# A change to a kernel

A Trainium2 kernel in raw Bass. Each change is traced through the code before it is run; then its result is given, and at the end why.

## The inputs

From the reference program:

~~~python
kernel_name = 'mk_adj_preln_d2_adj_r2_da2dc6'
_drawn_inputs = setup_inputs
def setup_inputs(seed: int=0):
    np.random.seed(seed)
    _w = jnp.asarray
    def _rec_inputs():
        import jax
        import jax.numpy as jnp
        _gk = jax.random.key(seed)
        x = -0.0002037 + 1 * jax.random.normal(jax.random.fold_in(_gk, 1), (5000, 128), jnp.float32)
        _a = jax.random.bernoulli(jax.random.fold_in(_gk, 2), 0.0004, (5000, 5000))
        _a = jnp.logical_or(_a, jnp.swapaxes(_a, -1, -2))
        _a = jnp.logical_or(_a, jnp.eye(5000, dtype=bool))
        _af = _a.astype(jnp.float32)
        adj = _af
        return (x, adj)
    x, adj = _rec_inputs()
    def _L0_gnn_setup():
        import jax, jax.numpy as jnp
        import numpy as np
        N = 5000
        F = 128
        C = 16
        AL = 0.1
        EPS = 1e-12
        key = jax.random.key(seed)
        k1, k2, k3, k4 = jax.random.split(key, 4)
        A = (jax.random.uniform(k1, (N, N)) > 0.99).astype(jnp.float32)
        x = jax.random.normal(k2, (N, F), dtype=jnp.float32)
        h0 = jax.random.normal(k3, (N, F), dtype=jnp.float32)
        labels = jax.random.randint(k4, (N,), 0, C)
        y = jax.nn.one_hot(labels, C, dtype=jnp.float32)
        return {'input': x, 'A': A, 'h0': h0, 'y': y}
    _L0_gnn_all = _L0_gnn_setup()
    _L0_gnn_in = {k: v for k, v in _L0_gnn_all.items() if k in ('h0', 'y')}
    del _L0_gnn_all
    def _L1_gnn_setup():
        import jax, jax.numpy as jnp
        import numpy as np
        N = 5000
        NFEAT = 128
        NHID = 128
        key = jax.random.key(seed)
        k1, k2, k3, k4 = jax.random.split(key, 4)
        x = jax.random.normal(k1, (N, NFEAT), dtype=jnp.float32)
        adj = jax.random.uniform(k2, (N, N), dtype=jnp.float32)
        stdv = 1.0 / np.sqrt(NHID)
        weight = jax.random.uniform(k3, (2 * NFEAT, NHID), dtype=jnp.float32, minval=-stdv, maxval=stdv)
        bias = jax.random.uniform(k4, (NHID,), dtype=jnp.float32, minval=-stdv, maxval=stdv)
        return {'x': x, 'adj': adj, 'weight': weight, 'bias': bias}
    _L1_gnn_all = _L1_gnn_setup()
    _L1_gnn_in = {k: v for k, v in _L1_gnn_all.items() if k in ('weight', 'bias')}
    del _L1_gnn_all
    return {'x': x, 'adj': adj, 'L0_gnn_h0': _L0_gnn_in['h0'], 'L0_gnn_y': _L0_gnn_in['y'], 'L1_gnn_weight': _L1_gnn_in['weight'], 'L1_gnn_bias': _L1_gnn_in['bias']}
def setup_inputs(seed=0):
    import zlib
    import numpy as np
    out = dict(_drawn_inputs(seed))
    spreads = {}
    factors = {'L1_gnn_bias': 3.172}
    for name, (base, spread) in spreads.items():
        noise = np.random.default_rng([zlib.crc32(name.encode()), seed]).standard_normal(out[name].shape)
        drawn = base * np.exp(spread * noise) if base else spread * noise
        out[name] = jnp.asarray(drawn.astype(out[name].dtype))
    for name, factor in factors.items():
        out[name] = (out[name] * factor).astype(out[name].dtype)
    return out
~~~

## The kernel

This version passes the check below. Parts that the changes do not touch are left out, as marked.

~~~python
from contextlib import ExitStack
# ... lines 2 to 13 stand in the diff
    FULL = N // P
    REST = N - FULL * P
    TILES = FULL + 1
    GROUP = 4
    GROUPS = TILES // GROUP
    SLOTS = 2
    def rows(k):
        return P if k < FULL else REST
    ctx = ExitStack()
    with ctx:
        def sb(name, shape):
            return ctx.enter_context(nc.sbuf_tensor("g_" + name, shape, F32))
        def bank(name):
            return ctx.enter_context(nc.psum_tensor("g_" + name, [P, GROUP * P], F32))
        def sem(name):
            return ctx.enter_context(nc.semaphore("g_" + name))
        raw = sb("raw", [P, N])
        nodes = sb("nodes", [P, TILES, F])
        start = sb("start", [P, TILES, F])
        hidden = sb("hidden", [P, TILES, F])
        labels = sb("labels", [P, TILES, C])
        labels_t = sb("labels_t", [C, TILES * P])
        adj_t = sb("adj_t", [P, SLOTS, GROUP * P])
        masked = sb("masked", [P, SLOTS, GROUP * P])
        absolute = sb("absolute", [P, SLOTS, GROUP * P])
        stats = sb("stats", [P, TILES, 6])
        mean = sb("mean", [P, TILES])
        variance = sb("variance", [P, TILES])
        apart = sb("apart", [P, TILES])
        spread = sb("spread", [P, TILES])
        inverse = sb("inverse", [P, TILES])
        l1_norm = sb("l1_norm", [P, 1])
        l1_inverse = sb("l1_inverse", [P, 1])
        scaled = sb("scaled", [P, F])
        own = sb("own", [P, F])
        own_t = sb("own_t", [F, P])
        support_t = sb("support_t", [F, P])
        w = sb("w", [F, 2, F])
        b_row = sb("b_row", [1, F])
        ones = sb("ones", [P, P])
        ident = sb("ident", [P, P])
        eps = sb("eps", [P, 1])
        adj_ps = [bank(f"adj_ps{i}") for i in range(SLOTS)]
        mask_ps = [bank(f"mask_ps{i}") for i in range(SLOTS)]
        sum_ps = bank("sum_ps")
# ... lines 59 to 61 left out
        constants = sem("constants")
        loaded = sem("loaded")
        raw_loaded = sem("raw_loaded")
        label_turned = sem("label_turned")
        label_copied = sem("label_copied")
        turned = sem("turned")
        ready = sem("ready")
        summed = sem("summed")
        tile_summed = sem("tile_summed")
        tile_done = sem("tile_done")
        vector_steps = sem("vector_steps")
# ... lines 73 to 76 left out
        product = sem("product")
        result_ready = sem("result_ready")
        stored = sem("stored")
# ... lines 80 to 84 left out
        def by_tile(ap):
            return ap[0:FULL * P, :].rearrange("(t p) f -> p t f", p=P)
        with nc.Block() as block:
            @block.gpsimd
            def _(pool):
                with guard(pool):
                    nc.gpsimd.memset(ones[:], 1.0).then_inc(constants, 1)
                    nc.gpsimd.memset(eps[:], LN_EPS).then_inc(constants, 1)
                    nc.gpsimd.memset(stats[:], 1.0).then_inc(constants, 1)
                    nc.gpsimd.memset(labels_t[:], 0.0).then_inc(constants, 1)
                    pool.wait_ge(constants, 4)
                    nc.gpsimd.affine_select(out=ident[:], in_=ones[:], compare_op=ALU.is_equal, fill=0.0,
                                            base=0, pattern=[[-1, P]], channel_multiplier=1).then_inc(constants, 1)
# ... lines 98 to 106 left out
                        def load(t, n):
                            sp.wait_ge(turned, (t + layer * TILES) * GROUPS + 1)
                            sp.dma_start(raw[0:n, :], adj[bass.ds(t * P, n), :]).then_inc(raw_loaded, 16)
# ... lines 110 to 178 left out
            def _(act):
                with guard(act):
                    act.wait_ge(constants, 5)
                    for layer in range(2):
                        act.wait_ge(moments_ready, layer + 1)
                        nc.scalar.activation(spread[:], variance[:], ACT.Sqrt,
                                             bias=eps[:]).then_inc(spread_ready, 1)
            @block.vector
            def _(v):
                with guard(v):
# ... lines 189 to 194 left out
                            def link(instruction):
                                step[0] += 1
                                instruction.then_inc(vector_steps, 1)
                                v.wait_ge(vector_steps, t * per_tile[0] + (before + step[0]))
# ... lines 199 to 201 left out
                            def link(instruction):
                                step[0] += 1
                                instruction.then_inc(vector_steps, 1)
                                v.wait_ge(vector_steps, before + step[0])
# ... lines 206 to 213 left out
                        def link(instruction):
                            done[0] += 1
                            instruction.then_inc(vector_steps, 1)
                            v.wait_ge(vector_steps, done[0])
# ... lines 218 to 244 left out
                    for g in range(GROUPS):
                        v.wait_ge(label_turned, g + 1)
                        cols = sum(rows(g * GROUP + b) for b in range(GROUP))
                        nc.vector.tensor_copy(labels_t[:, g * GROUP * P:g * GROUP * P + cols],
                                              adj_ps[g % SLOTS][0:C, 0:cols]).then_inc(label_copied, 1)
                    v.sem_inc(ready, SLOTS)
                    v.sem_inc(tile_done, 1)
                    for layer in range(2):
                        def tile(t, n, link):
                            at = t + layer * TILES
                            if layer == 1:
                                nc.vector.tensor_copy(own[0:n, :], hidden[0:n, t, :]).then_inc(operands_ready, 1)
                            for g in range(GROUPS):
                                v.wait_ge(turned, at * GROUPS + (g + 2))
                                v.wait_ge(summed, at * GROUPS + (g + 1))
                                whole = g < GROUPS - 1
                                def each(f):
                                    blocks = range(GROUP)
                                    if whole and n == P:
                                        return f(P, slice(0, GROUP * P))
                                    for b in blocks:
                                        last = f(rows(g * GROUP + b), slice(b * P, b * P + n))
                                    return last
                                s = g % SLOTS
                                last = each(lambda r, c: nc.vector.tensor_copy(adj_t[0:r, s, c], adj_ps[s][0:r, c]))
                                if layer == 0:
# ... lines 271 to 273 left out
                                    last = each(lambda r, c: nc.vector.scalar_tensor_tensor(
                                        out=absolute[0:r, s, c], in0=masked[0:r, s, c], scalar=-1.0,
                                        in1=masked[0:r, s, c], op0=ALU.mult, op1=ALU.max))
                                last.then_inc(ready, 1)
                            v.wait_ge(summed, at * GROUPS + (GROUPS + SLOTS))
                            if layer == 0:
                                link(nc.vector.tensor_scalar(l1_norm[0:n, :], l1_ps[0:n, 0:1], L1_EPS, None, ALU.max))
                                link(nc.vector.reciprocal(l1_inverse[0:n, :], l1_norm[0:n, :]))
                                link(nc.vector.tensor_scalar(scaled[0:n, :], sum_ps[0:n, 0:F], l1_inverse[0:n, :],
                                                             1.0 - ALPHA, ALU.mult, ALU.mult))
                                link(nc.vector.tensor_tensor(nodes[0:n, t, :], nodes[0:n, t, :], scaled[0:n, :],
                                                             ALU.add))
                                nc.vector.scalar_tensor_tensor(out=nodes[0:n, t, :], in0=start[0:n, t, :],
                                                               scalar=ALPHA, in1=nodes[0:n, t, :], op0=ALU.mult,
                                                               op1=ALU.add).then_inc(tile_done, 1)
                                v.wait_ge(tile_done, at + 2)
                            else:
                                v.wait_ge(tile_summed, t + 1)
                                link(nc.vector.tensor_copy(own_t[:, 0:n], own_ps[:, 0:n]))
                                nc.vector.tensor_copy(support_t[:, 0:n], sum_ps[0:F, 0:n]).then_inc(operands_ready, 1)
                                v.wait_ge(product, t + 1)
                                nc.vector.scalar_tensor_tensor(out=nodes[0:n, t, :], in0=out_ps[0:n, 0:F], scalar=0.0,
                                                               in1=nodes[0:n, t, :], op0=ALU.max,
                                                               op1=ALU.add).then_inc(result_ready, 1)
                                v.wait_ge(result_ready, t + 1)
                                v.sem_inc(tile_done, 1)
                        looped(tile)
# ... lines 301 to 312 stand in the diff
    import concourse.bacc as _bacc
    from concourse import mybir as _mybir
    from concourse.bass_utils import run_bass_kernel_spmd as _run
    nc = _bacc.Bacc("TRN2", target_bir_lowering=False, num_devices=1)
    arrays, args = {}, []
    for name in _INS:
        a = _np.ascontiguousarray(inputs[name])
        arrays[f"in_{name}"] = a
        args.append(nc.dram_tensor(f"in_{name}", a.shape, _mybir.dt.from_np(a.dtype), kind="ExternalInput").ap())
    out = nc.dram_tensor("out", inputs["x"].shape, _mybir.dt.float32, kind="ExternalOutput").ap()
    program(nc, *args, out)
    r = _run(nc, [arrays], core_ids=[0])
    return r.results[0]["out"]
~~~

## The check

Each version is built for the chip and then run in the instruction-level simulator with its race detector on. The run must end, and the outputs must be finite and agree with the reference within bounds. A version can fail by a data race, a semaphore race, a deadlock, NaN or inf, wrong values, a read of memory that it has not written, or a refusal by the build. The simulator fills memory that was never written with NaN and refuses most reads of bytes that still belong to an earlier tile. The race detector takes semaphore waits and drains, with what follows from them, as order. Queue order serves between TensorE's matmuls and transposes, except in the row-tile case below; on another engine it does not order a compute instruction's write after an earlier compute instruction's read, whatever the distance. It also counts as data races, when nothing orders them, two engines on one PSUM bank and 32-partition quadrant, reads included; two matmuls from different row tiles of one tiling mode into one bank and quadrant; and two Pool instructions in which different Q7 cores both read or both write the same 16 partitions, the cores being counted from each operand's start partition. A wait on an engine's compute instruction covers its earlier compute instructions. Most reads of SBUF or PSUM bytes last written under another tensor's name are refused, padding included.

## Change 1, to the kernel above

~~~diff
--- before.py
+++ after.py
@@ -2,12 +2,664 @@
 import concourse.bass as bass
 from concourse import mybir
 F32 = mybir.dt.float32
+F16 = mybir.dt.float16
+BF16 = mybir.dt.bfloat16
+F8 = mybir.dt.float8e4
+U8 = mybir.dt.uint8
+U32 = mybir.dt.uint32
+I32 = mybir.dt.int32
 ALU = mybir.AluOpType
 ACT = mybir.ActivationFunctionType
+AX = mybir.AxisListType
 P = 128
 LN_EPS = 1e-5
 L1_EPS = 1e-12
 ALPHA = 0.1
+def binary_path(nc, x, adj, h0, y, weight, bias, out, unfit):
+    N, F = x.shape
+    C = y.shape[1]
+    FULL = N // P
+    REST = N - FULL * P
+    TILES = FULL + 1
+    SIDE = 4
+    WIDE = SIDE * P
+    STRIPS = TILES // SIDE
+    LAST = STRIPS - 1
+    CHUNK = 8
+    CHUNKS = TILES // CHUNK
+    BANKS = 4
+    MASKS = 4
+    SLOTS = 8
+    LAG = 3
+    SUM = 2 * F + 1
+    SCALE = 4096.0
+    OTHER = 2.0 ** -12
+    ROUND = 1.5 * 2.0 ** 23
+    KEPT = 3
+    def nodes_of(t):
+        return P if t < FULL else REST
+    def parts(s):
+        return [nodes_of(SIDE * s + a) if isinstance(s, int) else P for a in range(SIDE)]
+    def wide(s):
+        return sum(parts(s))
+    ctx = ExitStack()
+    with ctx:
+        def sb(name, shape, dt=F32):
+            return ctx.enter_context(nc.sbuf_tensor(name, shape, dt))
+        def bank(name):
+            return ctx.enter_context(nc.psum_tensor(name, [P, WIDE], F32))
+        def sem(name):
+            return ctx.enter_context(nc.semaphore(name))
+        raw = sb("raw", [P, CHUNKS, SIDE, CHUNK * P])
+        first = sb("first", [P, TILES, SUM], F16)
+        second = sb("second", [P, TILES, 2 * F], F16)
+        nodes = sb("nodes", [P, TILES, F])
+        kept = sb("kept", [P, TILES, WIDE], F8)
+        label_row = sb("label_row", [P, TILES * P], BF16)
+        mask = sb("mask", [P, MASKS, WIDE], BF16)
+        masked = sb("masked", [P, SLOTS, WIDE], F8)
+        sums = sb("sums", [P, SIDE, SUM])
+        labels = sb("labels", [P, TILES, C])
+        hot = sb("hot", [P, TILES, C])
+        classes = sb("classes", [P, C])
+        label = sb("label", [P, TILES])
+        diagonal = sb("diagonal", [P, 2, WIDE], BF16)
+        stats = sb("stats", [P, TILES, 6])
+        mean = sb("mean", [P, TILES])
+        variance = sb("variance", [P, TILES])
+        apart = sb("apart", [P, TILES])
+        spread = sb("spread", [P, TILES])
+        inverse = sb("inverse", [P, TILES])
+        scaled = sb("scaled", [P, 2, WIDE])
+        norm = sb("norm", [P, SIDE])
+        some = sb("some", [P, TILES])
+        equal = sb("equal", [P, TILES])
+        some_all = sb("some_all", [P, STRIPS, TILES])
+        equal_all = sb("equal_all", [P, STRIPS, TILES])
+        ident = sb("ident", [P, P])
+        ones = sb("ones", [P, P])
+        ones16 = sb("ones16", [P, P], BF16)
+        w = sb("w", [F, 2, F])
+        b_all = sb("b_all", [P, F])
+        eps = sb("eps", [P, 1])
+        bad = sb("bad", [P, 4])
+        real = sb("real", [P, 1])
+        kept_dram = nc.dram_tensor("kept_dram", [STRIPS, P, TILES, WIDE], U8, kind="Internal").ap()
+        h0_stage = second[:, :, :].bitcast(F32)
+        spare = raw[:, :, :, :].rearrange("p c a f -> p (c a f)")[:, KEPT * TILES * WIDE // 4:]
+        own, own_t, support_t, partial, result = (spare[:, k * WIDE:(k + 1) * WIDE] for k in range(5))
+        inner, outer = (spare[:, k * WIDE:k * WIDE + STRIPS * TILES] for k in (5, 6))
+        kept_slots = raw[:, :, :, :].rearrange("p c a f -> p (c a f)").bitcast(F8)
+        def kept_slot(k):
+            return kept_slots[:, k * TILES * WIDE:(k + 1) * TILES * WIDE].rearrange("p (t i) -> p t i", i=WIDE)
+        turn_ps = [bank(f"turn_ps{i}") for i in range(BANKS)]
+        sum_ps = [bank(f"sum_ps{i}") for i in range(SIDE)]
+        constants = sem("constants")
+        CONSTANTS = 15
+        y_loaded = sem("y_loaded")
+        x_loaded = sem("x_loaded")
+        h0_loaded = sem("h0_loaded")
+        w_loaded = sem("w_loaded")
+        raw_in = [sem(f"raw_in{c}") for c in range(CHUNKS)]
+        spilled = [sem(f"spilled{c}") for c in range(CHUNKS)]
+        kept_in = [sem(f"kept_in{k}") for k in range(KEPT)]
+        labelled = sem("labelled")
+        diagonals = sem("diagonals")
+        spread_out = sem("spread_out")
+        label_rows = sem("label_rows")
+        moments = sem("moments")
+        varied = sem("varied")
+        rooted = sem("rooted")
+        inverted = sem("inverted")
+        centred = sem("centred")
+        rectified = sem("rectified")
+        high_ready = sem("high_ready")
+        split = sem("split")
+        joined = sem("joined")
+        turned = sem("turned")
+        kept_ready = sem("kept_ready")
+        mask_made = sem("mask_made")
+        masked_ready = sem("masked_ready")
+        summed = sem("summed")
+        counted = sem("counted")
+        sums_copied = sem("sums_copied")
+        norm_ready = sem("norm_ready")
+        x1_ready = sem("x1_ready")
+        vector_steps = sem("vector_steps")
+        pool_steps = sem("pool_steps")
+        own_joined = sem("own_joined")
+        own_turned = sem("own_turned")
+        operands = sem("operands")
+        supported = sem("supported")
+        product = sem("product")
+        result_ready = sem("result_ready")
+        stored = sem("stored")
+        pool_counts = sem("pool_counts")
+        product_read = sem("product_read")
+        added = sem("added")
+        passed = {e: sem(f"passed_{e}") for e in ("sp", "pe", "act", "v", "pool")}
+        bad_ready = sem("bad_ready")
+        bad_summed = sem("bad_summed")
+        verdict = sem("verdict")
+        def by_tile(ap):
+            return ap[0:FULL * P, :].rearrange("(t p) f -> p t f", p=P)
+        def over_strips(eng, body, stop=LAST):
+            body(0)
+            with eng.Fori(1, stop) as s:
+                body(s)
+            for s in range(stop, STRIPS):
+                body(s)
+        def over_strips2(eng, body, after_first=None):
+            body(LAST, 0, 0, SIDE - 1)
+            if after_first:
+                after_first()
+            with eng.Fori(0, LAST // KEPT) as r:
+                for k in range(KEPT):
+                    body(r * KEPT + k, r * KEPT + (k + 1), r, k)
+        def first_of(s):
+            return isinstance(s, int) and s == 0
+        def pieces(s, exact):
+            if exact and isinstance(s, int) and s == LAST:
+                return [(P, slice(SIDE * s, FULL), 0, SIDE - 1), (REST, slice(FULL, TILES), SIDE - 1, 1)]
+            return [(P, bass.ds(s * SIDE, SIDE), 0, SIDE)]
+        def combine(vector, link, k):
+            a, m, u, st = apart[:, 0:k], mean[:, 0:k], variance[:, 0:k], stats[:, 0:k, :]
+            link(vector.tensor_tensor(a, st[:, :, 1], st[:, :, 4], ALU.subtract))
+            link(vector.tensor_tensor(m, st[:, :, 1], st[:, :, 4], ALU.add))
+            link(vector.tensor_scalar(m, m, 0.5, None, ALU.mult))
+            link(vector.tensor_tensor(u, st[:, :, 2], st[:, :, 5], ALU.add))
+            link(vector.tensor_tensor(a, a, a, ALU.mult))
+            link(vector.tensor_scalar(a, a, 0.25 * F, None, ALU.mult))
+            link(vector.tensor_tensor(u, u, a, ALU.add))
+        def flat(ap):
+            return ap[:, :, :].rearrange("p s t -> p (s t)")
+        def chunk_columns(c):
+            return c * CHUNK * P, min(N, (c + 1) * CHUNK * P)
+        with nc.Block() as block:
+            @block.sync
+            def _(sp):
+                sp.wait_ge(constants, CONSTANTS)
+                sp.dma_start(labels[:, 0:FULL, :], by_tile(y)).then_inc(y_loaded, 16)
+                sp.dma_start(labels[0:REST, FULL, :], y[FULL * P:N, :]).then_inc(y_loaded, 16)
+                sp.dma_start(nodes[:, 0:FULL, :], by_tile(x)).then_inc(x_loaded, 16)
+                sp.dma_start(nodes[0:REST, FULL, :], x[FULL * P:N, :]).then_inc(x_loaded, 16)
+                def load(s, c):
+                    lo, hi = chunk_columns(c)
+                    full = sum(n == P for n in parts(s))
+                    sp.dma_start(raw[:, c, 0:full, 0:hi - lo],
+                                 adj[bass.ds(s * WIDE, full * P), lo:hi].rearrange("(a p) f -> p a f", p=P)
+                                 ).then_inc(raw_in[c], 16)
+                    if full < SIDE:
+                        sp.dma_start(raw[0:REST, c, full, 0:hi - lo], adj[FULL * P:N, lo:hi]).then_inc(raw_in[c], 16)
+                for c in range(CHUNKS):
+                    load(0, c)
+                hs = h0_stage.rearrange("p t f -> p (t f)").rearrange("p (t f) -> p t f", f=F)
+                sp.dma_start(hs[:, 0:FULL, :], by_tile(h0)).then_inc(h0_loaded, 16)
+                sp.dma_start(hs[0:REST, FULL, :], h0[FULL * P:N, :]).then_inc(h0_loaded, 16)
+                sp.dma_start(w[:, :, :], weight.rearrange("(k p) n -> p k n", p=F)).then_inc(w_loaded, 16)
+                sp.dma_start(b_all[:, :], bias.rearrange("(o n) -> o n", o=1).to_broadcast([P, F])
+                             ).then_inc(w_loaded, 16)
+                def strip(s):
+                    for c in range(CHUNKS):
+                        sp.wait_ge(turned, s * TILES + (c + 1) * CHUNK)
+                        if not isinstance(s, int) or s < LAST:
+                            load(s + 1, c)
+                            sp.wait_ge(kept_ready, s * TILES + (c + 1) * CHUNK)
+                            sp.sem_inc(passed["sp"], 1)
+                            sp.dma_start(kept_dram[bass.ds(s, 1), :, c * CHUNK:(c + 1) * CHUNK, :]
+                                         .rearrange("s p t i -> p (s t) i"),
+                                         kept[:, c * CHUNK:(c + 1) * CHUNK, :].bitcast(U8)).then_inc(spilled[c], 16)
+                over_strips(sp, strip, LAST - 1)
+                for c in range(CHUNKS):
+                    sp.wait_ge(spilled[c], 16 * LAST)
+                def fetch(s, k):
+                    sp.dma_start(kept_slot(k).bitcast(U8), kept_dram[bass.ds(s, 1), :, :, :].rearrange("s p t i -> p (s t) i")
+                                 ).then_inc(kept_in[k], 16)
+                for k in range(KEPT):
+                    fetch(k, k)
+                sp.wait_ge(result_ready, 1)
+                full = SIDE - 1
+                sp.dma_start(out[LAST * WIDE:FULL * P, :].rearrange("(a p) f -> p a f", p=P),
+                             result[:, 0:full * F].rearrange("p (a f) -> p a f", f=F)).then_inc(stored, 16)
+                sp.dma_start(out[FULL * P:N, :], result[0:REST, full * F:SIDE * F]).then_inc(stored, 16)
+                def again(r, more):
+                    for k in range(KEPT):
+                        s = r * KEPT + k
+                        sp.wait_ge(result_ready, s + 2)
+                        sp.dma_start(out[bass.ds(s * WIDE, WIDE), :].rearrange("(a p) f -> p a f", p=P),
+                                     result[:, :].rearrange("p (a f) -> p a f", f=F)).then_inc(stored, 16)
+                        if more:
+                            fetch(s + KEPT, k)
+                with sp.Fori(0, LAST // KEPT - 1) as r:
+                    again(r, True)
+                again(LAST // KEPT - 1, False)
+                sp.wait_ge(stored, 16 * (LAST + 2))
+            @block.tensor
+            def _(pe):
+                pe.wait_ge(constants, CONSTANTS)
+                for g in range(STRIPS):
+                    pe.wait_ge(diagonals, g + 1)
+                    if g >= SIDE:
+                        pe.wait_ge(label_rows, g - SIDE + 1)
+                    nc.tensor.matmul(sum_ps[g % SIDE][:, :], ones16[:, :], diagonal[:, g % 2, :],
+                                     start=True, stop=True).then_inc(spread_out, 1)
+                pe.wait_ge(label_rows, STRIPS)
+                pe.sem_inc(summed, SLOTS)
+                def turn(s, j):
+                    c = j // CHUNK
+                    if j % CHUNK == 0:
+                        pe.wait_ge(raw_in[c], s * 16 + (16 if not isinstance(s, int) or s < LAST else 32))
+                    pe.wait_ge(masked_ready, s * TILES + (j + 1))
+                    col = (j % CHUNK) * P
+                    for a, n in enumerate(parts(s)):
+                        last = nc.tensor.transpose(turn_ps[j % BANKS][0:nodes_of(j), a * P:a * P + n],
+                                                   raw[0:n, c, a, col:col + nodes_of(j)], ident[0:n, 0:n])
+                    last.then_inc(turned, 1)
+                def multiply(s, j):
+                    pe.wait_ge(masked_ready, s * TILES + (j + 1 + BANKS))
+                    if j % SIDE == 0 and isinstance(s, int) and s == 0:
+                        pe.wait_ge(split, j // SIDE + 1)
+                    if j == 0 and not (isinstance(s, int) and s == 0):
+                        pe.wait_ge(sums_copied, s * SIDE)
+                    pe.sem_inc(passed["pe"], 1)
+                    for a, n in enumerate(parts(s)):
+                        last = nc.tensor.matmul(sum_ps[a][0:n, 0:SUM], masked[:, j % SLOTS, a * P:a * P + n],
+                                                first[:, j, :], start=j == 0, stop=j == TILES - 1)
+                    last.then_inc(summed, 1)
+                for j in range(LAG):
+                    turn(0, j)
+                def strip(s):
+                    for j in range(TILES):
+                        if j + LAG < TILES:
+                            turn(s, j + LAG)
+                        elif not isinstance(s, int) or s < LAST:
+                            turn(s + 1, j + LAG - TILES)
+                        multiply(s, j)
+                over_strips(pe, strip, LAST - 1)
+                def strip2(s, q, r, source, support_ps):
+                    pe.wait_ge(own_joined, q + 1)
+                    for a in range(SIDE):
+                        last = nc.tensor.transpose(turn_ps[0][:, a * P:(a + 1) * P], own[:, a * P:(a + 1) * P], ident[:, :])
+                    last.then_inc(own_turned, 1)
+                    if not first_of(q):
+                        pe.wait_ge(kept_in[source], r * 16 + 16)
+                    src = kept if first_of(q) else kept_slot(source)
+                    pe.sem_inc(passed["pe"], 1)
+                    for j in range(TILES):
+                        if first_of(q) and j % SIDE == 0:
+                            pe.wait_ge(split, STRIPS + j // SIDE + 1)
+                        for part in range(2):
+                            last = nc.tensor.matmul(support_ps[:, 0:wide(s)], second[:, j, part * F:(part + 1) * F],
+                                                    src[:, j, 0:wide(s)],
+                                                    start=j == 0 and part == 0, stop=j == TILES - 1 and part == 1)
+                        if j == CHUNK:
+                            pe.wait_ge(operands, q * 2 + 1)
+                            if not first_of(q):
+                                pe.wait_ge(product_read, q)
+                            for a, n in enumerate(parts(s)):
+                                own_product = nc.tensor.matmul(turn_ps[1][0:n, a * F:(a + 1) * F],
+                                                               own_t[:, a * P:a * P + n], w[:, 0, :],
+                                                               start=True, stop=True)
+                            own_product.then_inc(product, 1)
+                            pe.sem_inc(passed["pe"], 1)
+                    last.then_inc(supported, 1)
+                    pe.wait_ge(operands, q * 2 + 2)
+                    for a, n in enumerate(parts(s)):
+                        last = nc.tensor.matmul(turn_ps[2][0:n, a * F:(a + 1) * F], support_t[:, a * P:a * P + n],
+                                                w[:, 1, :], start=True, stop=True)
+                    last.then_inc(product, 1)
+                pe.wait_ge(w_loaded, 32)
+                over_strips2(pe, lambda s, q, r, k: strip2(s, q, r, k, sum_ps[k]))
+                pe.wait_ge(bad_ready, 1)
+                nc.tensor.matmul(turn_ps[3][0:1, 0:1], bad[:, 3:4], ones[:, 0:1],
+                                 start=True, stop=True).then_inc(bad_summed, 1)
+            @block.scalar
+            def _(act):
+                act.wait_ge(constants, CONSTANTS)
+                for g in range(STRIPS):
+                    act.wait_ge(spread_out, g + 1)
+                    nc.scalar.activation(label_row[:, g * WIDE:(g + 1) * WIDE], sum_ps[g % SIDE][:, :],
+                                         ACT.Copy).then_inc(label_rows, 1)
+                act.wait_ge(varied, 1)
+                nc.scalar.activation(spread[:, :], variance[:, :], ACT.Sqrt, bias=eps[:]).then_inc(rooted, 1)
+                def rectify(index, buffer, target, s):
+                    act.wait_ge(centred, index + 1)
+                    act.sem_inc(passed["act"], 1)
+                    nc.scalar.activation(scaled[:, buffer, :], scaled[:, buffer, :], ACT.Relu,
+                                         scale=SCALE).then_inc(rectified, 1)
+                    act.wait_ge(rectified, index + 1)
+                    act.sem_inc(passed["act"], 1)
+                    for rows, tiles, lo, n in pieces(s, target is second):
+                        last = nc.scalar.activation(target[0:rows, tiles, 0:F],
+                                                    scaled[0:rows, buffer, lo * F:(lo + n) * F]
+                                                    .rearrange("p (a f) -> p a f", f=F), ACT.Copy)
+                    last.then_inc(high_ready, 1)
+                def copy_sums(s):
+                    act.wait_ge(summed, (s + 1) * TILES + SLOTS)
+                    act.wait_ge(x1_ready, s + 1)
+                    for a in range(0, 2):
+                        nc.scalar.activation(sums[:, a, :], sum_ps[a][:, 0:SUM], ACT.Copy).then_inc(sums_copied, 1)
+                rectify(0, 0, first, 0)
+                rectify(1, 1, first, 1)
+                def strip(s):
+                    for j in range(TILES):
+                        if j % CHUNK == 0:
+                            act.wait_ge(counted, s * CHUNKS + (j // CHUNK + 1))
+                            if not first_of(s):
+                                act.wait_ge(spilled[j // CHUNK], s * 16)
+                        act.wait_ge(turned, s * TILES + (j + 1))
+                        act.sem_inc(passed["act"], 1)
+                        r = nodes_of(j)
+                        nc.scalar.activation(kept[0:r, j, 0:wide(s)], turn_ps[j % BANKS][0:r, 0:wide(s)].bitcast(U32),
+                                             ACT.Sign, accum_out=some[0:r, j:j + 1],
+                                             saturate=False).then_inc(kept_ready, 1)
+                        if first_of(s):
+                            if j % SIDE == 1 and j // SIDE + 2 < STRIPS:
+                                k = j // SIDE + 2
+                                rectify(k, k % 2, first, k)
+                        else:
+                            if j == 2:
+                                copy_sums(s - 1)
+                            if j == 16:
+                                act.wait_ge(varied, s + 1)
+                                nc.scalar.activation(spread[:, 0:SIDE], variance[:, 0:SIDE], ACT.Sqrt,
+                                                     bias=eps[:]).then_inc(rooted, 1)
+                            if j == 28:
+                                rectify(s + (STRIPS - 1), 0, second, s - 1)
+                over_strips(act, strip)
+                copy_sums(LAST)
+                act.wait_ge(varied, STRIPS + 1)
+                nc.scalar.activation(spread[:, 0:SIDE], variance[:, 0:SIDE], ACT.Sqrt, bias=eps[:]).then_inc(rooted, 1)
+                rectify(2 * STRIPS - 1, 0, second, LAST)
+                def strip2(s, q, r, k):
+                    act.wait_ge(own_turned, q + 1)
+                    nc.scalar.activation(own_t[:, :], turn_ps[0][:, :], ACT.Copy, scale=1.0 / SCALE).then_inc(operands, 1)
+                    act.wait_ge(supported, q + 1)
+                    nc.scalar.activation(support_t[:, 0:wide(s)], sum_ps[k][:, 0:wide(s)], ACT.Copy,
+                                         scale=1.0 / SCALE).then_inc(operands, 1)
+                over_strips2(act, strip2)
+            @block.vector
+            def _(v):
+                done = [0]
+                def link(instruction):
+                    done[0] += 1
+                    instruction.then_inc(vector_steps, 1)
+                    v.wait_ge(vector_steps, done[0])
+                v.wait_ge(constants, CONSTANTS)
+                v.wait_ge(y_loaded, 32)
+                link(nc.vector.tensor_scalar(hot[:, :, :], labels[:, :, :], 1.0, None, ALU.is_equal))
+                weighted = scaled[:, :, :].rearrange("p a f -> p (a f)")[:, 0:TILES * C].rearrange("p (t c) -> p t c", c=C)
+                link(nc.vector.tensor_tensor(weighted, hot[:, :, :],
+                                             classes[:, :].unsqueeze(1).to_broadcast([P, TILES, C]), ALU.mult))
+                nc.vector.reduce_sum(label[:, :], weighted, AX.X).then_inc(labelled, 1)
+                v.wait_ge(labelled, 1)
+                v.wait_ge(x_loaded, 32)
+                for t in range(TILES):
+                    last = nc.vector.bn_stats(stats[:, t, :], nodes[:, t, :])
+                link(last)
+                combine(nc.vector, link, TILES)
+                nc.vector.tensor_scalar(variance[:, :], variance[:, :], 1.0 / F, None, ALU.mult).then_inc(varied, 1)
+                v.wait_ge(rooted, 1)
+                link(nc.vector.reciprocal(inverse[:, :], spread[:, :]))
+                def centre(k):
+                    if k >= 2:
+                        v.wait_ge(split, k - 1)
+                    for a in range(SIDE):
+                        t = k * SIDE + a
+                        last = nc.vector.tensor_scalar(scaled[:, k % 2, a * F:(a + 1) * F], nodes[:, t, :],
+                                                       mean[:, t:t + 1], inverse[:, t:t + 1],
+                                                       ALU.subtract, ALU.mult)
+                    last.then_inc(centred, 1)
+                centre(0)
+                centre(1)
+                v.sem_inc(masked_ready, BANKS)
+                before = done[0]
+                LINKS = 2
+                def make_mask(s, j):
+                    nc.vector.tensor_scalar(mask[:, j % MASKS, :], label_row[:, bass.ds(s * WIDE, WIDE)],
+                                            label[:, j:j + 1], OTHER, ALU.is_equal, ALU.max).then_inc(mask_made, 1)
+                def copy_sums(s, link):
+                    v.wait_ge(summed, (s + 1) * TILES + SLOTS)
+                    v.wait_ge(x1_ready, s + 1)
+                    for a in range(2, SIDE):
+                        n = parts(s)[a]
+                        nc.vector.tensor_copy(sums[0:n, a, :], sum_ps[a][0:n, 0:SUM]).then_inc(sums_copied, 1)
+                    v.wait_ge(sums_copied, (s + 1) * SIDE)
+                    link(nc.vector.tensor_scalar(norm[:, :], sums[:, :, SUM - 1], L1_EPS, None, ALU.max))
+                    link(nc.vector.reciprocal(norm[:, :], norm[:, :]))
+                    nc.vector.tensor_scalar(norm[:, :], norm[:, :], (1.0 - ALPHA) / SCALE, None,
+                                            ALU.mult).then_inc(norm_ready, 1)
+                def moments_of(s):
+                    v.wait_ge(x1_ready, s + 2)
+                    v.sem_inc(passed["v"], 1)
+                    for a in range(SIDE):
+                        last = nc.vector.bn_stats(stats[:, a, :], nodes[:, s * SIDE + a, :])
+                    last.then_inc(moments, 1)
+                def invert(s):
+                    v.wait_ge(rooted, s + 2)
+                    nc.vector.reciprocal(inverse[:, 0:SIDE], spread[:, 0:SIDE]).then_inc(inverted, 1)
+                v.wait_ge(label_rows, STRIPS)
+                make_mask(0, 0)
+                def strip(s):
+                    step = [0]
+                    def link(instruction):
+                        step[0] += 1
+                        instruction.then_inc(vector_steps, 1)
+                        v.wait_ge(vector_steps, (s - 1) * LINKS + (before + step[0]))
+                    for j in range(TILES):
+                        if j % CHUNK == 0:
+                            v.wait_ge(counted, s * CHUNKS + (j // CHUNK + 1))
+                        v.wait_ge(kept_ready, s * TILES + (j + 1))
+                        v.wait_ge(summed, s * TILES + (j + 1))
+                        v.wait_ge(mask_made, s * TILES + (j + 1))
+                        if j + 1 < TILES:
+                            make_mask(s, j + 1)
+                        elif not (isinstance(s, int) and s == LAST):
+                            make_mask(s + 1, 0)
+                        else:
+                            v.sem_inc(passed["v"], 1)
+                        r = nodes_of(j)
+                        nc.vector.scalar_tensor_tensor(
+                            out=masked[0:r, j % SLOTS, 0:wide(s)], in0=turn_ps[j % BANKS][0:r, 0:wide(s)],
+                            scalar=1.0, in1=mask[0:r, j % MASKS, 0:wide(s)], op0=ALU.is_equal, op1=ALU.mult,
+                            accum_out=equal[0:r, j:j + 1], saturate=False).then_inc(masked_ready, 1)
+                        if first_of(s):
+                            if j % SIDE == 1 and j // SIDE + 2 < STRIPS:
+                                centre(j // SIDE + 2)
+                        else:
+                            if j == 2:
+                                copy_sums(s - 1, link)
+                            if j == 12:
+                                moments_of(s - 1)
+                            if j == 20:
+                                invert(s - 1)
+                over_strips(v, strip)
+                done[0] = before + LINKS * LAST
+                copy_sums(LAST, link)
+                moments_of(LAST)
+                invert(LAST)
+                def strip2(s, q, r, k):
+                    def each(f):
+                        for piece in pieces(s, True):
+                            last = f(*piece)
+                        return last
+                    def cols(ap, rows, lo, n):
+                        return ap[0:rows, lo * F:(lo + n) * F].rearrange("p (a f) -> p a f", f=F)
+                    v.wait_ge(product, q * 2 + 1)
+                    each(lambda rows, tiles, lo, n: nc.vector.tensor_tensor(
+                        cols(partial, rows, lo, n), cols(turn_ps[1], rows, lo, n),
+                        b_all[0:rows, :].unsqueeze(1).to_broadcast([rows, n, F]), ALU.add)).then_inc(added, 1)
+                    v.wait_ge(added, q * 3 + 1)
+                    v.wait_ge(product, q * 2 + 2)
+                    each(lambda rows, tiles, lo, n: nc.vector.tensor_tensor(
+                        cols(partial, rows, lo, n), cols(partial, rows, lo, n), cols(turn_ps[2], rows, lo, n),
+                        ALU.add)).then_inc(added, 1)
+                    v.wait_ge(added, q * 3 + 2)
+                    v.sem_inc(product_read, 1)
+                    if not first_of(q):
+                        v.wait_ge(stored, q * 16 + 16)
+                    each(lambda rows, tiles, lo, n: nc.vector.tensor_scalar(
+                        cols(partial, rows, lo, n), cols(partial, rows, lo, n), 0.0, None, ALU.max)).then_inc(added, 1)
+                    v.wait_ge(added, q * 3 + 3)
+                    each(lambda rows, tiles, lo, n: nc.vector.tensor_tensor(
+                        cols(result, rows, lo, n), cols(partial, rows, lo, n), nodes[0:rows, tiles, :],
+                        ALU.add)).then_inc(result_ready, 1)
+                def check():
+                    v.wait_ge(counted, STRIPS * CHUNKS + CHUNKS)
+                    link(nc.vector.tensor_scalar(inner[:, :], flat(equal_all), ROUND, ROUND, ALU.add, ALU.subtract))
+                    link(nc.vector.tensor_tensor(outer[:, :], flat(equal_all), inner[:, :], ALU.subtract))
+                    link(nc.vector.scalar_tensor_tensor(out=inner[:, :], in0=outer[:, :], scalar=1.0 / OTHER,
+                                                        in1=inner[:, :], op0=ALU.mult, op1=ALU.add))
+                    link(nc.vector.tensor_tensor(outer[:, :], flat(some_all), inner[:, :], ALU.subtract))
+                    link(nc.vector.reduce_sum(bad[:, 0:1], outer[:, :], AX.X))
+                    zeros = weighted
+                    link(nc.vector.tensor_scalar(zeros, labels[:, :, :], 0.0, None, ALU.is_equal))
+                    for at, (counts, number) in enumerate(((hot[:, :, :], 1.0), (zeros, C - 1.0))):
+                        link(nc.vector.reduce_sum(apart[:, :], counts, AX.X))
+                        link(nc.vector.tensor_scalar(apart[:, :], apart[:, :], number, None, ALU.not_equal))
+                        link(nc.vector.tensor_tensor(apart[:, FULL:TILES], apart[:, FULL:TILES], real[:, :], ALU.mult))
+                        link(nc.vector.reduce_sum(bad[:, at + 1:at + 2], apart[:, :], AX.X))
+                    nc.vector.reduce_sum(bad[:, 3:4], bad[:, 0:3], AX.X).then_inc(bad_ready, 1)
+                over_strips2(v, strip2, check)
+                v.wait_ge(bad_summed, 1)
+                link(nc.vector.tensor_scalar(bad[0:1, 0:1], turn_ps[3][0:1, 0:1], 0.0, None, ALU.is_gt))
+                nc.vector.tensor_copy(unfit[:, :], bad[0:1, 0:1]).then_inc(verdict, 1)
+                v.wait_ge(verdict, 1)
+            @block.gpsimd
+            def _(pool):
+                constant = [0]
+                def known(instruction):
+                    constant[0] += 1
+                    instruction.then_inc(constants, 1)
+                def then(instruction):
+                    known(instruction)
+                    pool.wait_ge(constants, constant[0])
+                known(nc.gpsimd.memset(nodes[:, FULL, :], 0.0))
+                known(nc.gpsimd.memset(second[:, FULL, :], 0.0))
+                known(nc.gpsimd.memset(labels[:, FULL, :], 0.0))
+                known(nc.gpsimd.memset(kept[:, FULL, :], 0.0))
+                known(nc.gpsimd.memset(some[:, :], 0.0))
+                known(nc.gpsimd.memset(equal[:, :], 0.0))
+                known(nc.gpsimd.memset(eps[:, :], LN_EPS))
+                known(nc.gpsimd.memset(ones16[:, :], 1.0))
+                known(nc.gpsimd.iota(classes[:, :], pattern=[[1, C]], base=0, channel_multiplier=0,
+                                     allow_small_or_imprecise_dtypes=True))
+                then(nc.gpsimd.memset(real[:, :], 0.0))
+                known(nc.gpsimd.memset(real[0:REST, :], 1.0))
+                then(nc.gpsimd.memset(first[:, 0:FULL, SUM - 1], 1.0))
+                known(nc.gpsimd.tensor_copy(first[:, FULL, SUM - 1:SUM], real[:, :]))
+                then(nc.gpsimd.memset(ones[:, :], 1.0))
+                known(nc.gpsimd.affine_select(out=ident[:, :], in_=ones[:, :], compare_op=ALU.is_equal, fill=0.0,
+                                              base=0, pattern=[[-1, P]], channel_multiplier=1))
+                assert constant[0] == CONSTANTS
+                pool.wait_ge(constants, CONSTANTS)
+                done = [0]
+                def link(instruction):
+                    done[0] += 1
+                    instruction.then_inc(pool_steps, 1)
+                    pool.wait_ge(pool_steps, done[0])
+                pool.sem_inc(counted, CHUNKS)
+                pool.sem_inc(x1_ready, 1)
+                pool.wait_ge(labelled, 1)
+                for g in range(STRIPS):
+                    if g >= 2:
+                        pool.wait_ge(spread_out, g - 1)
+                    nc.gpsimd.tensor_tensor(diagonal[:, g % 2, :].rearrange("p (a q) -> p a q", q=P),
+                                            ident[:, :].unsqueeze(1).to_broadcast([P, SIDE, P]),
+                                            label[:, g * SIDE:(g + 1) * SIDE].unsqueeze(2).to_broadcast([P, SIDE, P]),
+                                            ALU.mult).then_inc(diagonals, 1)
+                def buffered(buffer):
+                    return scaled[:, buffer, :].rearrange("p (a f) -> p a f", f=F)
+                def split_low(index, buffer, target, s):
+                    pool.wait_ge(high_ready, index + 1)
+                    pool.sem_inc(passed["pool"], 1)
+                    for rows, tiles, lo, n in pieces(s, target is second):
+                        last = nc.gpsimd.tensor_tensor(target[0:rows, tiles, F:2 * F],
+                                                       buffered(buffer)[0:rows, lo:lo + n, :],
+                                                       target[0:rows, tiles, 0:F], ALU.subtract)
+                    last.then_inc(split, 1)
+                for k in range(STRIPS):
+                    split_low(k, k % 2, first, k)
+                pool.wait_ge(h0_loaded, 32)
+                stage = h0_stage.rearrange("p t f -> p (t f)").rearrange("p (t f) -> p t f", f=F)
+                for k in range(STRIPS):
+                    tiles = slice(k * SIDE, (k + 1) * SIDE)
+                    link(nc.gpsimd.tensor_scalar(stage[:, tiles, :], stage[:, tiles, :], ALPHA, None, ALU.mult))
+                    link(nc.gpsimd.tensor_tensor(nodes[:, tiles, :], nodes[:, tiles, :], stage[:, tiles, :], ALU.add))
+                link(nc.gpsimd.memset(second[:, FULL, :], 0.0))
+                before = done[0]
+                LINKS = 12
+                def put_counts(s, c):
+                    pool.wait_ge(masked_ready, s * TILES + ((c + 1) * CHUNK + BANKS))
+                    pool.sem_inc(passed["pool"], 1)
+                    cols = slice(c * CHUNK, (c + 1) * CHUNK)
+                    nc.gpsimd.tensor_copy(some_all[:, s, cols], some[:, cols]).then_inc(pool_counts, 1)
+                    nc.gpsimd.tensor_copy(equal_all[:, s, cols], equal[:, cols]).then_inc(pool_counts, 1)
+                    pool.wait_ge(pool_counts, s * (2 * CHUNKS) + 2 * (c + 1))
+                    pool.sem_inc(counted, 1)
+                def linker(s):
+                    step = [0]
+                    def link(instruction):
+                        step[0] += 1
+                        instruction.then_inc(pool_steps, 1)
+                        pool.wait_ge(pool_steps, s * LINKS + (before + step[0]))
+                        pool.sem_inc(passed["pool"], 1)
+                    return link
+                def residual(s, link):
+                    pool.wait_ge(norm_ready, s + 1)
+                    pool.sem_inc(passed["pool"], 1)
+                    tiles = bass.ds(s * SIDE, SIDE)
+                    link(nc.gpsimd.tensor_tensor(buffered(1), sums[:, :, 0:F], sums[:, :, F:2 * F], ALU.add))
+                    link(nc.gpsimd.tensor_tensor(buffered(1), buffered(1),
+                                                 norm[:, :].unsqueeze(2).to_broadcast([P, SIDE, F]), ALU.mult))
+                    nc.gpsimd.tensor_tensor(nodes[:, tiles, :], nodes[:, tiles, :], buffered(1),
+                                            ALU.add).then_inc(x1_ready, 1)
+                def moments_to_variance(s, link):
+                    pool.wait_ge(moments, s + 1)
+                    pool.sem_inc(passed["pool"], 1)
+                    combine(nc.gpsimd, link, SIDE)
+                    nc.gpsimd.tensor_scalar(variance[:, 0:SIDE], variance[:, 0:SIDE], 1.0 / F, None,
+                                            ALU.mult).then_inc(varied, 1)
+                def centre(s, link):
+                    pool.wait_ge(inverted, s + 1)
+                    pool.wait_ge(x1_ready, s + 2)
+                    pool.sem_inc(passed["pool"], 1)
+                    link(nc.gpsimd.tensor_tensor(buffered(0), nodes[:, bass.ds(s * SIDE, SIDE), :],
+                                                 mean[:, 0:SIDE].unsqueeze(2).to_broadcast([P, SIDE, F]), ALU.subtract))
+                    nc.gpsimd.tensor_tensor(buffered(0), buffered(0),
+                                            inverse[:, 0:SIDE].unsqueeze(2).to_broadcast([P, SIDE, F]),
+                                            ALU.mult).then_inc(centred, 1)
+                def strip(s):
+                    if first_of(s):
+                        for c in range(CHUNKS):
+                            put_counts(s, c)
+                        return
+                    link = linker(s - 1)
+                    residual(s - 1, link)
+                    put_counts(s, 0)
+                    moments_to_variance(s - 1, link)
+                    put_counts(s, 1)
+                    centre(s - 1, link)
+                    put_counts(s, 2)
+                    split_low(s + (STRIPS - 1), 0, second, s - 1)
+                    put_counts(s, 3)
+                    put_counts(s, 4)
+                over_strips(pool, strip)
+                link = linker(LAST)
+                residual(LAST, link)
+                moments_to_variance(LAST, link)
+                centre(LAST, link)
+                split_low(2 * STRIPS - 1, 0, second, LAST)
+                def strip2(s, q, r, k):
+                    if first_of(q):
+                        pool.wait_ge(split, 2 * STRIPS)
+                    else:
+                        pool.wait_ge(own_turned, q)
+                    pool.sem_inc(passed["pool"], 1)
+                    tiles = bass.ds(s * SIDE, SIDE)
+                    nc.gpsimd.tensor_tensor(own.rearrange("p (a f) -> p a f", f=F), second[:, tiles, 0:F], second[:, tiles, F:2 * F],
+                                            ALU.add).then_inc(own_joined, 1)
+                over_strips2(pool, strip2)
 def general_path(nc, x, adj, h0, y, weight, bias, out, guard):
     N, F = x.shape
     C = y.shape[1]
@@ -301,12 +953,11 @@
                         if layer == 0:
                             layernorm(1)
 def program(nc, x, adj, h0, y, weight, bias, out):
-    class Always:
-        def __enter__(self):
-            return None
-        def __exit__(self, *a):
-            return False
-    general_path(nc, x, adj, h0, y, weight, bias, out, lambda eng: Always())
+    with nc.sbuf_tensor("unfit", [1, 1], I32) as unfit:
+        binary_path(nc, x, adj, h0, y, weight, bias, out, unfit)
+        def unfit_only(eng):
+            return eng.If(eng.value_load(unfit[0:1, 0:1]) != 0)
+        general_path(nc, x, adj, h0, y, weight, bias, out, unfit_only)
 _INS = ['x', 'adj', 'L0_gnn_h0', 'L0_gnn_y', 'L1_gnn_weight', 'L1_gnn_bias']
 def kernel(**inputs):
     import numpy as _np
~~~

### Trace

1. Hunks in order.
   - Hunk 1 adds dtype names, `AX`, and `binary_path`. The new function has its own SBUF tensors, eight PSUM banks (`turn_ps0..3`, `sum_ps0..3`), `kept_dram`, many semaphores, and programs for five engines.
   - Hunk 2 changes `program`. It allocates `unfit` [1,1] I32, runs `binary_path`, then runs `general_path` under `eng.If(unfit != 0)`.

2. Shapes: N=5000, F=128, C=16, FULL=39, REST=8, TILES=40, STRIPS=10, LAST=9, CHUNKS=5, WIDE=512, SUM=257. Does SBUF hold it?
   - `raw` takes 81920 bytes. `first` takes 20560; `second`, `nodes` and `kept` take 20480 each. The running total is 163920.
   - `label_row` 10240, `mask` 4096, `masked` 4096, `sums` 4112, `labels` with `hot` 5120: 191584.
   - `diagonal` 2048, `scaled` 4096, `some_all` with `equal_all` 3200, and roughly 5160 for the small tensors: about 206090.
   - The Trainium skill's SBUF page gives about 208 KiB usable, which is 212992. About 6.9 KB remains. PSUM is 4 + 4 = 8 banks, exactly full.

3. Constants. `known` and `then` on Pool run 15 times (nodes, second, labels, kept, some, equal, eps, ones16, classes, real, real, first, first, ones, ident). This equals `CONSTANTS = 15`, so the starting waits are met.

4. Is the padding of tile 39 clean? `multiply` reads all 128 partitions of `masked[:, 7, ...]`, while j=39 writes only 8 rows. The other rows hold j=31 values, which are finite. They meet `first[8:, 39, :]`, which is zero, since `nodes[:, FULL]` is memset, centres to zero, and the last column copies `real`. `second[:, FULL]` is zeroed again after the h0 staging, and `pieces(s, True)` writes only rows 0..7. The products are zero.

5. Are the transpose banks reused safely? `turn(s, j)` waits for `masked_ready >= s*40 + j+1`. With the initial `BANKS` = 4, that means tile j-4 has finished, the last user of bank j%4. The ScalarE reader comes before it, because VectorE waits for `kept_ready`. No two engines share a bank here.

6. Is `mask` rewritten under a read? `make_mask(s, j+1)` uses slot (j+1)%4, last read by tile j-3. The preceding `v.wait_ge(mask_made, s*TILES + (j+1))` waits on mask j, issued after tile j-2's multiply on the same engine. A wait on a compute instruction covers that engine's earlier compute instructions, so tile j-3 is finished.
   For `masked`, `summed >= s*40+j+1` minus the initial 8 gives multiply j-8, matching eight slots.

7. Loads. `raw_in[c]` before the last strip is 9*16 = 144, and two DMAs add 32, giving 176. PE waits for 9*16+32 = 176. `spilled[c]` reaches 16*9 = 144 before the fetches, and SP has seen `turned` 400 before overwriting `raw`.

8. VectorE's step counter. `LINKS = 2`. In a strip with s >= 1, only `copy_sums` calls `link`, twice. The wait is `(s - 1) * LINKS + (before + step[0])`: strip 1 gives before+1 and before+2, strip 2 gives before+3 and before+4. Count and constant agree.

9. Pool's step counter has the same form with `LINKS = 12`. Which instructions increment `pool_steps`?
   - Before the strips, the loop over ten groups calls `link` twice, and the memset of `second[:, FULL, :]` once: `before` = 21.
   - `residual`: the addition of `sums` and the multiply by `norm`, 2 links. Its third instruction increments `x1_ready`.
   - `moments_to_variance` calls `combine(nc.gpsimd, link, SIDE)`: subtract, add, times 0.5, add, a*a, times 0.25*F, u+a. That is 7 links. The closing scale increments `varied`.
   - `centre`: the subtraction, 1 link. The multiply increments `centred`.
   - `put_counts` increments `pool_counts` and `counted`; `split_low` increments `split`. Neither touches `pool_steps`.
   The total is 2 + 7 + 1 = 10 per strip, against a stride of 12. No other engine increments `pool_steps`.

10. Could a `then_inc` elsewhere supply the two missing steps? `linker` performs one `instruction.then_inc(pool_steps, 1)` per call, and its `sem_inc` goes to `passed["pool"]`. The vector `combine` in the prologue uses the VectorE link on `vector_steps`. Nothing supplies them.

11. Hand run of `pool.wait_ge(pool_steps, s * LINKS + (before + step[0]))`.
    - Strip 0 does only the five `put_counts`.
    - Strip 1 uses `linker(0)`: waits 22 to 31, values 22 to 31, all met. The value ends at 31.
    - Strip 2, the second trip of `Fori(1, LAST)`, since `over_strips` on Pool has symbolic s, uses `linker(1)`. The first link raises `pool_steps` from 31 to 32, then waits for 1*12 + 21 + 1 = 34.
    - Only Pool raises the semaphore, and Pool is the engine waiting, so 34 is never reached.

12. Who stops behind it? `residual(1)` never completes, so `x1_ready` stays at 2. VectorE at strip 2, j=12 waits in `moments_of(1)` for `x1_ready >= 3`. ScalarE stops at j=16 on `varied >= 3` at the latest. PE and SP then starve. Does anything stop sooner? In strip 1, VectorE's j=12 wait needs `x1_ready` 2, given by `residual(0)`; `varied` 2, `rooted` 2, `inverted` 1 and `centred` 11 follow in turn, so strip 1 finishes.

13. Remaining places. The count test uses `OTHER` = 2^-12: at most 512 entries give 0.125, so adding and subtracting `ROUND` separates the two counts, and 0/1 data would give a zero verdict. `spare` ends at float 3472 of 5120. Strip 2's other semaphores are consistent. No earlier race or refusal appears in what was traced.

14. Weighing. The Pool stride mismatch does not depend on timing: every schedule reaches strip 2 and waits for 34 with 32 available. A build refusal over some operand form, such as fp8 against fp16 in the matmul, is only a residual possibility. The forecast is a hang in the second trip of Pool's strip loop.

Verdict before the run: it deadlocks (chance of passing: 4 in 100).

### Result

The version deadlocked.

~~~text
DeadlockException: Deadlock detected!
simulate(): machine quiescent with 6 timeline(s) still parked — deadlock:
  Core 0: PL waits for an instruction of its own.
  The program has branches, so an instruction said to be still to come may never run.
  Core 0: PL is stuck at I-4592 (EventSemaphore, just before kernel.py:613): pool_steps (Sem141) is 32 and must be >= 34. PL I-4584 (TensorTensor, kernel.py:612) adds 1 on each pass of its loop, and PL is stuck in that loop at I-4592; 29 more instructions would add to it.
  Core 0: PE is stuck at I-971 (EventSemaphore, just before kernel.py:266): masked_ready (Sem134) is 97 and must be >= 98. DVE I-3660 (TensorScalarPtr, kernel.py:462) adds 1 on each pass of its loop, and DVE is stuck in that loop at I-3771; 79 more instructions would add to it.
  Core 0: DVE is stuck at I-3771 (EventSemaphore, just before kernel.py:436): x1_ready (Sem139) is 2 and must be >= 3. PL I-4598 (TensorTensor, kernel.py:615) adds 1 on each pass of its loop, and PL is stuck in that loop at I-4592; 2 more instructions would add to it.
  Core 0: ACT is stuck at I-2980 (Activation, kernel.py:365): varied (Sem123) is 2 and must be >= 3. PL I-4664 (TensorScalarPtr, kernel.py:621) adds 1 on each pass of its loop, and PL is stuck in that loop at I-4592; 2 more instructions would add to it.
  Core 0: SP is stuck at I-6648 (FusedRegOps, just before kernel.py:189): turned (Sem131) is 97 and must be >= 104. PE I-789 (Matmult, kernel.py:255) adds 1 on each pass of its loop, and PE is stuck in that loop at I-971; 116 more instructions would add to it.
~~~

## Trying a fix

Steps 9 to 11 found this fault: the message's `pool_steps` value of 32 against 34 is exactly step 11's first wait in strip 2. The PE, DVE, ACT and SP lines follow from it. The repair has to make Pool's `LINKS` equal step 9's ten calls.

~~~diff
--- before.py
+++ after.py
@@ -589,5 +589,5 @@
                 link(nc.gpsimd.memset(second[:, FULL, :], 0.0))
                 before = done[0]
-                LINKS = 12
+                LINKS = 10
                 def put_counts(s, c):
                     pool.wait_ge(masked_ready, s * TILES + ((c + 1) * CHUNK + BANKS))
~~~

With a stride of 10, strip 2 waits for 32 to 41 and receives those values; `linker(LAST)` starts from 111 and waits for 112. Exact waits also keep each link ordered. No tensor or instruction is added, so space is unchanged. The remaining risk is a race, a wrong value or a later deadlock in strips 2 to 9 or in the second layer, which the hang kept from running; the counts of `stored`, `product` and `kept_in` agree there. Chance of passing: 92 in 100.

The patched version failed with a data race.

~~~text
RaceCondition: Single-core race (core 0)
WRITE(raw) without proper synchronization with prior op READ(raw) which is DVE instruction #1019, but this WRITE is only synchronized with DVE instructions through #1018.
Prior Instruction I-4338 : DVE TensorTensor out=[dt.float32@raw_set+17408:[[20480, 128], [1, 512]]] in=[dt.float32@raw_set+16896:[[20480, 128], [1, 512]], dt.float32@nodes_set:R[DVE_tmp_4345][[5120, 128], [1, 512]]] op=AluOpType.add  update:S[result_ready]++1
Current Instruction I-4354 : DVE TensorTensor wait:S[product]>=R[DVE_tmp_4351] out=[dt.float32@raw_set+16896:[[20480, 128], [1, 512]]] in=[dt.float32@turn_ps1_set:[[512, 128], [1, 512]], dt.float32@b_all_set:[[128, 128], [0, 4], [1, 128]]] op=AluOpType.add  update:S[added]++1
~~~

### A second try, on top of the first

The first fault is gone and another that it hid now shows: all strips ran, and the race lies in `strip2` on VectorE. DVE instruction #1019, I-4338, adds `partial` (offset 16896) and `nodes` into `result` (17408) and increments `result_ready`. I-4354 is the next body's first addition, which writes `partial`. It waits only for `product`, which PE raises from `own_t` and `product_read`, without `result_ready`. The last VectorE wait before it, `added` at q*3+3, covers the maximum, #1018, and not the reader. Change 1 set this off with a `strip2` that ends on an unwaited read. The repair must place the reader's completion before the next write. A wait for `result_ready` at q + 1 after that reader does so and leaves both counts alone.

~~~diff
--- before.py
+++ after.py
@@ -505,4 +505,5 @@
                         cols(result, rows, lo, n), cols(partial, rows, lo, n), nodes[0:rows, tiles, :],
                         ALU.add)).then_inc(result_ready, 1)
+                    v.wait_ge(result_ready, q + 1)
                 def check():
                     v.wait_ge(counted, STRIPS * CHUNKS + CHUNKS)
~~~

Each body raises `result_ready` once, so body q meets q + 1 by itself and no cycle of waits can form. The next write of `partial` then follows its last reader. The wait also covers body 0, whose two pieces end in one increment. `own_t`, `support_t` and the banks are held by `own_turned`, `supported` and `product_read`. What remains is a race between later bodies or a wrong value that the stop kept from showing, a small risk. Chance of passing: 90 in 100.

The patched version passed the check.

The run confirms both repairs together: strides of 10 meet every link, and the next body's write of `partial` follows its last reader. The `LINKS` change alone still raced, and the patched version was not run on a chip. The patch cures both faults. After body 0 the waits in `check` already covered the read, and after the last body nothing writes `partial`, so the added wait is not needed in those two places. The second try named too few waits for the banks: `turn_ps[0]` and the `sum_ps` banks are held by PE's waits for `operands`.

## Why change 1 failed

The deciding rules come from the code and the check. The stride per trip must equal the increments per trip, and on an engine other than TensorE a compute instruction's write after an earlier compute instruction's read needs a wait that covers the read or an explicit drain between them. Before the change there was no `binary_path`; `general_path` strides its links by `per_tile[0]` and waits for `result_ready` at `t + 1` in each layer 1 tile. A chip would hang too on the stride, since no instruction can supply the missing two; this was not run there.

The trace in hindsight. The forecast was right. Steps 9 to 11 decided it, and step 12's chain matches the message for VectorE and ScalarE.

Step 13 is false in "Strip 2's other semaphores are consistent" if that is read as covering `strip2`. There VectorE ends on a read of `partial`, and the next body writes it after waiting for `product` at `q * 2 + 1`. That product needs `product_read`, which is raised before the read. The first try's run showed this as a data race once the deadlock was gone, and the patched version, with a wait for `result_ready`, passed.

The results also settle that the build accepts the operands, which step 14 left open.

To carry over. When a loop's semaphore waits use a hand-written stride per trip, count the increments that one trip really makes and compare them with the stride, then compute the first wait of the second trip. Then check that the last read of each buffer in a trip is ordered before the next trip's write, by a wait, an explicit drain or what follows from one; among compute instructions queue order alone serves only between TensorE's matmuls and transposes, and there not between different row tiles of one tiling mode in one bank and quadrant.
